# Attention mask sum moved from GpSimd and VectorE to TensorE matmuls into PSUM banks 0–3, with bf16 mask operands, a bf16 identity and renumbered constant counts

A Trainium2 kernel in raw Bass, reviewed for correctness before it was run.

## The reference

~~~python
import numpy as np
import jax
import jax.numpy as jnp
def _softmax(x, axis=-1):
    return jax.nn.softmax(x, axis=axis)
def _gelu(x):
    return jax.nn.gelu(x, approximate=True)
def _silu(x):
    return jax.nn.silu(x)
def _sigmoid(x):
    return jax.nn.sigmoid(x)
def _layernorm(x, axis=-1, eps=1e-05):
    m = jnp.mean(x, axis=axis, keepdims=True)
    v = jnp.var(x, axis=axis, keepdims=True)
    return (x - m) / jnp.sqrt(v + eps)
def _scatter_add(tgt, idx, src, axis=0):
    return tgt.at[idx].add(src)
def _segment_sum(src, seg, n):
    return jax.ops.segment_sum(src, seg, n)
kernel_name = 'mk_xattn_ffn_d1_seqx_r8_1d90e1'
def setup_inputs(seed: int=0):
    np.random.seed(seed)
    _w = jnp.asarray
    def _rec_inputs():
        import jax
        import jax.numpy as jnp
        _rk = jax.random.key(seed)
        x = 0.5 + 0.2887 * jax.random.normal(jax.random.fold_in(_rk, 1), (4, 256, 256), jnp.float32)
        _lenS = 256 - jax.random.randint(jax.random.fold_in(_rk, 7), (4,), 0, max(1, 256 // 4) + 1, jnp.int32)
        _lenS2 = 256 - jax.random.randint(jax.random.fold_in(_rk, 8), (4,), 0, max(1, 256 // 4) + 1, jnp.int32)
        _ctx_512P = jax.random.normal(jax.random.fold_in(_rk, 11), (4, 16, 64), jnp.float32)
        _ctx_512c = jax.random.dirichlet(jax.random.fold_in(_rk, 511), 0.3 * jnp.ones((16,), jnp.float32), (4, 256))
        _ctx_512t = jnp.einsum('bsk,bkd->bsd', _ctx_512c, _ctx_512P)
        _ctx_512t = _ctx_512t * jax.lax.rsqrt(jnp.mean(jnp.square(_ctx_512t)) + 1e-12) * 0.953939
        ctx_512 = 7.22013e-05 + 1.00017 * (_ctx_512t + 0.3 * jax.random.normal(jax.random.fold_in(_rk, 611), (4, 256, 64), jnp.float32))
        _validS = jnp.arange(256)[None, :] < _lenS[:, None]
        _validS2 = jnp.arange(256)[None, :] < _lenS2[:, None]
        _causal = jnp.tril(jnp.ones((256, 256), dtype=bool))
        mask_SxS2_bk1 = jnp.broadcast_to(_validS2[0:1, :], (256, 256))
        mask_BxS2_bf0 = jnp.logical_not(jnp.ones((4, 256), dtype=bool))
        return (x, ctx_512, mask_SxS2_bk1, mask_BxS2_bf0)
    x, ctx_512, mask_SxS2_bk1, mask_BxS2_bf0 = _rec_inputs()
    def _L0_xattn_setup():
        import jax, jax.numpy as jnp
        import numpy as np
        B, S, H = (8, 256, 64)
        key = jax.random.key(seed)
        kq, kk, kqc, kwq, kwk = jax.random.split(key, 5)
        q = jax.random.normal(kq, (B, S, H), dtype=jnp.float32)
        k = jax.random.normal(kk, (B, S, H), dtype=jnp.float32)
        qc_score = jax.random.uniform(kqc, (B, S, S), dtype=jnp.float32)
        attn_mask = jnp.triu(jnp.ones((S, S), dtype=bool), k=1)
        key_padding_mask = jnp.zeros((B, S), dtype=bool)
        scale = 1.0 / np.sqrt(H)
        Wq = jax.random.normal(kwq, (H, H), dtype=jnp.float32) * scale
        Wk = jax.random.normal(kwk, (H, H), dtype=jnp.float32) * scale
        bq = jnp.zeros((H,), dtype=jnp.float32)
        bk = jnp.zeros((H,), dtype=jnp.float32)
        return {'q': q, 'k': k, 'attn_mask': attn_mask, 'key_padding_mask': key_padding_mask, 'qc_score': qc_score, 'Wq': Wq, 'bq': bq, 'Wk': Wk, 'bk': bk}
    _L0_xattn_all = _L0_xattn_setup()
    _L0_xattn_in = {k: v for k, v in _L0_xattn_all.items() if k in ('Wq', 'bq', 'Wk', 'bk')}
    del _L0_xattn_all
    def _L0_ffn_setup():
        import jax, jax.numpy as jnp
        import numpy as np
        B, T, D, E, F, K, ND = (2, 32, 256, 64, 64, 4, 4)
        H = F * K
        N_SHARED = 2
        key = jax.random.key(seed)
        ks = jax.random.split(key, 12)
        s = lambda k, shape: jax.random.normal(k, shape, jnp.float32) * 0.02
        x = jax.random.normal(ks[0], (B, T, D), jnp.float32)
        Wr = s(ks[1], (E, D))
        router_bias = jnp.zeros((E,), jnp.float32)
        affinity = s(ks[2], (E, ND))
        te_W1 = s(ks[3], (D // 2, D))
        te_b1 = jnp.zeros((D // 2,), jnp.float32)
        te_W2 = s(ks[4], (ND, D // 2))
        te_b2 = jnp.zeros((ND,), jnp.float32)
        Wg = s(ks[5], (E, D, F))
        Wu = s(ks[6], (E, D, F))
        Wd = s(ks[7], (E, F, D))
        Sg = s(ks[8], (N_SHARED, D, H))
        Su = s(ks[9], (N_SHARED, D, H))
        Sd = s(ks[10], (N_SHARED, H, D))
        return dict(x=x, Wr=Wr, router_bias=router_bias, affinity=affinity, te_W1=te_W1, te_b1=te_b1, te_W2=te_W2, te_b2=te_b2, Wg=Wg, Wu=Wu, Wd=Wd, Sg=Sg, Su=Su, Sd=Sd)
    _L0_ffn_all = _L0_ffn_setup()
    _L0_ffn_in = {k: v for k, v in _L0_ffn_all.items() if k in ('Wr', 'router_bias', 'affinity', 'te_W1', 'te_b1', 'te_W2', 'te_b2', 'Wg', 'Wu', 'Wd', 'Sg', 'Su', 'Sd')}
    del _L0_ffn_all
    return {'x': x, 'ctx_512': ctx_512, 'mask_SxS2_bk1': mask_SxS2_bk1, 'mask_BxS2_bf0': mask_BxS2_bf0, 'L0_xattn_Wq': _L0_xattn_in['Wq'], 'L0_xattn_bq': _L0_xattn_in['bq'], 'L0_xattn_Wk': _L0_xattn_in['Wk'], 'L0_xattn_bk': _L0_xattn_in['bk'], 'L0_ffn_Wr': _L0_ffn_in['Wr'], 'L0_ffn_router_bias': _L0_ffn_in['router_bias'], 'L0_ffn_affinity': _L0_ffn_in['affinity'], 'L0_ffn_te_W1': _L0_ffn_in['te_W1'], 'L0_ffn_te_b1': _L0_ffn_in['te_b1'], 'L0_ffn_te_W2': _L0_ffn_in['te_W2'], 'L0_ffn_te_b2': _L0_ffn_in['te_b2'], 'L0_ffn_Wg': _L0_ffn_in['Wg'], 'L0_ffn_Wu': _L0_ffn_in['Wu'], 'L0_ffn_Wd': _L0_ffn_in['Wd'], 'L0_ffn_Sg': _L0_ffn_in['Sg'], 'L0_ffn_Su': _L0_ffn_in['Su'], 'L0_ffn_Sd': _L0_ffn_in['Sd']}
def reference(x, ctx_512, mask_SxS2_bk1, mask_BxS2_bf0, L0_xattn_Wq, L0_xattn_bq, L0_xattn_Wk, L0_xattn_bk, L0_ffn_Wr, L0_ffn_router_bias, L0_ffn_affinity, L0_ffn_te_W1, L0_ffn_te_b1, L0_ffn_te_W2, L0_ffn_te_b2, L0_ffn_Wg, L0_ffn_Wu, L0_ffn_Wd, L0_ffn_Sg, L0_ffn_Su, L0_ffn_Sd):
    import jax
    import jax.numpy as jnp
    def _L0_xattn_ref(q, k, attn_mask, key_padding_mask, qc_score, Wq, bq, Wk, bk):
        import jax, jax.numpy as jnp
        import numpy as np
        B, S, H = (8, 256, 64)
        qp = jnp.einsum('bsh,oh->bso', q, Wq) + bq
        kp = jnp.einsum('bth,oh->bto', k, Wk) + bk
        scaling = jnp.asarray(float(H) ** (-0.5), dtype=qp.dtype)
        scores = jnp.einsum('bsh,bth->bst', qp, kp) * scaling
        scores = scores * qc_score
        mask = attn_mask[None, :, :] | key_padding_mask[:, None, :]
        scores = jnp.where(mask, -jnp.inf, scores)
        return jax.nn.softmax(scores, axis=-1)
    def _L0_ffn_ref(x, Wr, router_bias, affinity, te_W1, te_b1, te_W2, te_b2, Wg, Wu, Wd, Sg, Su, Sd):
        import jax, jax.numpy as jnp
        import numpy as np
        B, T, D, E, F, K, ND = (2, 32, 256, 64, 64, 4, 4)
        H = F * K
        N_SHARED = 2
        b, t, d = x.shape
        n = b * t
        flat = x.reshape(n, d)
        xm = x.mean(axis=1)
        h1 = jax.nn.gelu(xm @ te_W1.T + te_b1, approximate=False)
        task_dist = jax.nn.softmax(h1 @ te_W2.T + te_b2, axis=-1)
        dom = task_dist @ affinity.T
        logits = (flat @ Wr.T).reshape(b, t, E) + 0.5 * dom[:, None, :]
        logits = logits.reshape(n, E)
        scores = jax.nn.softmax(logits, axis=-1)
        _, topk_idx = jax.lax.top_k(logits + router_bias, K)
        topk_scores = jnp.take_along_axis(scores, topk_idx, axis=-1)
        topk_scores = topk_scores / (topk_scores.sum(-1, keepdims=True) + 1e-08)
        combine = jnp.zeros((n, E), x.dtype).at[jnp.arange(n)[:, None], topk_idx].add(topk_scores)
        g = jnp.einsum('nd,edf->enf', flat, Wg)
        u = jnp.einsum('nd,edf->enf', flat, Wu)
        h = jax.nn.silu(g) * u
        hw = h * combine.T[:, :, None]
        out = jnp.einsum('enf,efd->nd', hw, Wd)
        for i in range(Sg.shape[0]):
            sh = jax.nn.silu(flat @ Sg[i]) * (flat @ Su[i])
            out = out + sh @ Sd[i]
        return out.reshape(b, t, d)
    x = x + _L0_xattn_ref(ctx_512, ctx_512, mask_SxS2_bk1, mask_BxS2_bf0, _layernorm(x, axis=-1), L0_xattn_Wq, L0_xattn_bq, L0_xattn_Wk, L0_xattn_bk)
    x = x + _L0_ffn_ref(_layernorm(x, axis=-1), L0_ffn_Wr, L0_ffn_router_bias, L0_ffn_affinity, L0_ffn_te_W1, L0_ffn_te_b1, L0_ffn_te_W2, L0_ffn_te_b2, L0_ffn_Wg, L0_ffn_Wu, L0_ffn_Wd, L0_ffn_Sg, L0_ffn_Su, L0_ffn_Sd)
    return x
_drawn_inputs = setup_inputs
def setup_inputs(seed=0):
    import zlib
    import numpy as np
    out = dict(_drawn_inputs(seed))
    spreads = {'L0_xattn_bq': (0.0, 0.8),
     'L0_xattn_bk': (0.0, 0.8),
     'L0_ffn_router_bias': (0.0, 0.8),
     'L0_ffn_te_b1': (0.0, 2.0),
     'L0_ffn_te_b2': (0.0, 2.0)}
    factors = {'L0_ffn_Wr': 7.691,
     'L0_ffn_affinity': 8.0,
     'L0_ffn_te_W1': 182.265,
     'L0_ffn_te_W2': 8.0,
     'L0_ffn_Wg': 7.189,
     'L0_ffn_Wu': 7.097,
     'L0_ffn_Wd': 7.109,
     'L0_ffn_Sg': 6.796,
     'L0_ffn_Su': 6.7,
     'L0_ffn_Sd': 6.72}
    for name, (base, spread) in spreads.items():
        noise = np.random.default_rng([zlib.crc32(name.encode()), seed]).standard_normal(out[name].shape)
        drawn = base * np.exp(spread * noise) if base else spread * noise
        out[name] = jnp.asarray(drawn.astype(out[name].dtype))
    for name, factor in factors.items():
        out[name] = (out[name] * factor).astype(out[name].dtype)
    return out
~~~

## The kernel before

This version passed the check below.

Parts that the change does not touch are left out, as marked.

~~~python
from contextlib import ExitStack
import concourse.bass as bass
from concourse import mybir
F32 = mybir.dt.float32
F16 = mybir.dt.float16
BF16 = mybir.dt.bfloat16
I32 = mybir.dt.int32
U32 = mybir.dt.uint32
U8 = mybir.dt.uint8
ALU = mybir.AluOpType
ACT = mybir.ActivationFunctionType
AX = mybir.AxisListType
P = 128
B, S, D = 4, 256, 256
H = 64
E, F, K, ND = 64, 64, 4, 4
NSH, HSH = 2, 256
N = B * S
NT = N // P
TPB = S // P
DC = D // P
HB = P // 2
NP = E // 2
MAXOV = 64
SLOTS = (NP + MAXOV) * P
STEP = N
NJ = NT * K
GJ = 2 * K
BIG = 1e30
SENTINEL = -3e38
CHOSEN = 3e38
ROUND = 12582912.0
SKIP = 5001.0
EPS = 1e-5
U = 4
HEAD = 2
XB = 4
YB = 4
GU_LAG, D_LAG = 1, 3
LG_BANK = (4, 6)
NC = 8
EARLY = 2
NR = NJ // GJ
def build_xattn_moe(nc, x, proj, amask, kmask, router, task, b2, rbias, shared, wgu, wd, out):
    z_dram = nc.dram_tensor("z_rows", (N, D), F32, kind="Internal").ap()
    y_dram = nc.dram_tensor("y_slots", (SLOTS, D), I32, kind="Internal").ap()
    with ExitStack() as ctx:
        def sb(name, shape, dt=F32):
            return ctx.enter_context(nc.sbuf_tensor(name, shape, dt))
        def sem(name):
            return ctx.enter_context(nc.semaphore(name))
# ... lines 52 to 54 left out
        sgu_sb = shared_sb[:, 0:NSH * 2 * DC * HSH].rearrange("p (i g c h) -> p i g c h", i=NSH, g=2, c=DC)
        sd_sb = shared_sb[:, NSH * 2 * DC * HSH:].rearrange("p (q d) -> p q d", d=D)
        proj_sb = sb("proj_sb", [P, N + 2 * H + 2])
        router_sb = sb("router_sb", [P, DC * E + DC * P + ND + 1])
        wr_sb = router_sb[:, 0:DC * E].rearrange("p (c e) -> p c e", c=DC)
        te1_sb = router_sb[:, DC * E:DC * (E + P)].rearrange("p (c j) -> p c j", c=DC)
        te2_sb = router_sb[:, DC * (E + P):DC * (E + P) + ND]
        b1_sb = router_sb[:, DC * (E + P) + ND:]
        aff_sb = sb("aff_sb", [ND, E])
        b2_sb = sb("b2_sb", [B, ND])
        rb_sb = sb("rb_sb", [P, E])
        amask_sb = sb("amask_sb", [P, TPB, S], U8)
        kmask_sb = sb("kmask_sb", [P, B * S], U8)
        xs = sb("xs", [P, NT, D])
        z = sb("z", [P, NT, D])
        zT = sb("zT", [P, DC, N])
        hsh = sb("hsh", [P, NSH * DC, N])
        qc = hsh[:, 0:2, :].rearrange("p a n -> p (a n)").rearrange("p (i d) -> p i d", d=D)
        mb = hsh[:, 2:4, :].rearrange("p a (b s) -> p a b s", b=B)
        qkT = sb("qkT", [P, 2, N])
        sgu_v = qkT[:, :, :].rearrange("p a (r n) -> p a r n", r=2)
        sc = sb("sc", [P, 2, TPB, S])
        kneg = z[:, 0:B, :].rearrange("p b t -> p (b t)")
        aneg = z[:, B:B + TPB, :]
        xg = sb("xg", [P, XB, D])
        xgT = sb("xgT", [P, 2, DC, P])
        sg = sb("sg", [P, 2, F])
        hh = sb("hh", [P, 2, 2, F])
        hT = sb("hT", [P, 2, P])
        ysb = sb("ysb", [P, YB, D])
        hh2 = sb("hh2", [P, 2, P])
        tok_now = sb("tok_now", [P, XB], U32)
        ident = sb("ident", [P, P])
        ones_bf = sb("ones_bf", [P, P], BF16)
        tri = sb("tri", [P, P], BF16)
        tri_less = sb("tri_less", [E, E], BF16)
        lanes = sb("lanes", [P, P, GJ], F16)
        pair_lanes = sb("pair_lanes", [P, P, GJ], F16)
        e_step = sb("e_step", [1, E], BF16)
        tok_no = sb("tok_no", [P, NT])
        st = sb("st", [P, NT, 6])
        mv1 = sb("mv1", [P, NT, 2])
        mv2 = sb("mv2", [P, NT, 2])
        rstd1 = sb("rstd1", [P, NT])
        rstd2 = sb("rstd2", [P, NT])
        nmr1 = sb("nmr1", [P, NT])
        nmr2 = sb("nmr2", [P, NT])
# ... lines 102 to 142 left out
        turns = sb("turns", [1, 2], I32)
        pick = sb("pick", [P, NJ])
        junk = z[:, 0, :].rearrange("p (n e) -> p n e", e=E)
        zden = sb("zden", [P, 3, NT])
        wgt = sb("wgt", [P, NJ])
        pb = [ctx.enter_context(nc.psum_tensor(f"pb{i}", [P, 512], F32)) for i in range(8)]
        ld_proj, ld_mask, ld_router = sem("ld_proj"), sem("ld_mask"), sem("ld_router")
        ld_task, ld_b2, ld_rb, ld_shared, ld_kmask = sem("ld_task"), sem("ld_b2"), sem("ld_rb"), sem("ld_shared"), sem("ld_kmask")
        ld_x = [sem(f"ld_x{b}") for b in range(B)]
        ld_gu = [sem(f"ld_gu{n}") for n in range(8)]
        ld_d = [sem(f"ld_d{n}") for n in range(4)]
        step_ok = sem("step_ok")
        const_ok, warm_ok, aneg_ok, mask_ok = sem("const_ok"), sem("warm_ok"), sem("aneg_ok"), sem("mask_ok")
        proj_ps, qk_sb = sem("proj_ps"), sem("qk_sb")
        stat1, mv1_ok, var1, rstd1_ok, nmr1_ok, qc_ok = sem("stat1"), sem("mv1_ok"), sem("var1"), sem("rstd1_ok"), sem("nmr1_ok"), sem("qc_ok")
        score_ps, score_x, score_m, nmax_ok, exp_ok = (sem("score_ps"), sem("score_x"), sem("score_m"), sem("nmax_ok"), sem("exp_ok"))
        keep_ok, rinv_ok, x1_ok = sem("keep_ok"), sem("rinv_ok"), sem("x1_ok")
        stat2, mv2_ok, var2, rstd2_ok, nmr2_ok, z_ok = (
            sem("stat2"), sem("mv2_ok"), sem("var2"), sem("rstd2_ok"), sem("nmr2_ok"), sem("z_ok"))
        z_out = sem("z_out")
        zT_ps, zT_sb = sem("zT_ps"), sem("zT_sb")
        h1_ps, h1_ok, tl_ps, task_dve, task_exp, td_ps, tdT_ok = (
            sem("h1_ps"), sem("h1_ok"), sem("tl_ps"), sem("task_dve"), sem("task_exp"), sem("td_ps"), sem("tdT_ok"))
        logit_ps, lb_ok, top_ok, cut_ok, marked_ok, chosen_ok = (
            sem("logit_ps"), sem("lb_ok"), sem("top_ok"), sem("cut_ok"), sem("marked_ok"), sem("chosen_ok"))
# ... lines 168 to 200 left out
            for s in range(NP + HEAD * U):
                step(head(s), s % U, s - s % U - NP, s)
            n_turns, end = counts()
            with eng.Fori(HEAD, n_turns) as turn:
                for k in range(U):
                    step(lambda lag: (False, turn * U + (k - lag), (k - lag) % U, turn * U + (k - lag - (k - lag) % U)), k, turn * U, None)
            for k in range(lags - 1):
                step(lambda lag: (False, end + (k - lag), (k - lag) % U, end + (k - lag - (k - lag) % U)) if k < lag else None, k, end, None)
            return end
        @block.sync
        def _(sp):
            sp.dma_start(proj_sb[0:H, :], proj).then_inc(ld_proj, 16)
            sp.dma_start(xs[:, 0:TPB, :], x_rows(x, 0)).then_inc(ld_x[0], 16)
            sp.dma_start(kmask_sb[:, :], kmask.partition_broadcast(P)).then_inc(ld_kmask, 16)
            sp.dma_start(amask_sb[:, :, :], amask.rearrange("(c p) t -> p c t", p=P)).then_inc(ld_mask, 16)
            for b in range(1, B):
                sp.dma_start(xs[:, TPB * b:TPB * (b + 1), :], x_rows(x, b)).then_inc(ld_x[b], 16)
            sp.dma_start(router_sb[:, :], router).then_inc(ld_router, 16)
            sp.dma_start(aff_sb[:, :], task).then_inc(ld_task, 16)
            sp.dma_start(b2_sb[:, :], b2.partition_broadcast(B)).then_inc(ld_b2, 16)
            sp.dma_start(rb_sb[:, :], rbias.partition_broadcast(P)).then_inc(ld_rb, 16)
            sp.dma_start(shared_sb[:, :], shared).then_inc(ld_shared, 16)
            def load_weights(n):
                sp.dma_start(wgu_sb[:, 8 * n:8 * (n + 1), :, :].rearrange("p e c f -> p e (c f)"),
                             wgu[8 * n:8 * (n + 1), :, :].rearrange("e p n -> p e n")).then_inc(ld_gu[n], 16)
                if n % 2 == 0:
# ... lines 227 to 231 left out
            for b in range(B):
                sp.wait_ge(z_ok, TPB * (b + 1))
                sp.dma_start(x_rows(z_dram, b), z[:, TPB * b:TPB * (b + 1), :]).then_inc(z_out, 16)
                load_weights(4 + b)
            for t in range(NP):
                sp.wait_ge(y_sb, t + 1)
                sp.dma_start(y_dram[t * P:(t + 1) * P, :], ysb[:, t % YB, :].bitcast(I32)).then_inc(y_out[t % YB], 16)
            n_turns = turn_count(sp)
            with sp.Fori(0, n_turns) as turn:
                for k in range(U):
                    sp.wait_ge(y_sb, turn * U + (NP + k + 1))
                    sp.dma_start(y_dram[bass.ds((turn * U + (NP + k)) * P, P), :],
                                 ysb[:, k % YB, :].bitcast(I32)).then_inc(y_out[k % YB], 16)
            for i in range(NT):
                sp.wait_ge(mixed, (i + 1) * K)
                sp.wait_ge(shared_in, i + 1)
                sp.dma_start(out[i * P:(i + 1) * P, :], xs[:, i, :]).then_inc(out_ok, 16)
            sp.wait_ge(out_ok, 16 * NT)
        @block.gpsimd
        def _(pool):
            g = nc.gpsimd
            g.memset(mhalf[:, :], -0.5).then_inc(const_ok, 1)
            g.memset(warm[:, :], 0.0).then_inc(warm_ok, 1)
            g.memset(ident[:, :], 0.0).then_inc(const_ok, 1)
            g.memset(ones_bf[:, :], 1.0).then_inc(const_ok, 1)
            g.iota(lanes[:, :, :], [[1, P], [0, GJ]], base=0, channel_multiplier=0, allow_small_or_imprecise_dtypes=True).then_inc(const_ok, 1)
            g.iota(tok_no[:, :], [[P, NT]], base=1, channel_multiplier=1, allow_small_or_imprecise_dtypes=True).then_inc(const_ok, 1)
            g.iota(e_step[:, :], [[STEP, E]], base=0, channel_multiplier=0, allow_small_or_imprecise_dtypes=True).then_inc(step_ok, 1)
            pool.wait_ge(const_ok, 3)
            g.affine_select(out=ident[:, :], in_=ident[:, :], compare_op=ALU.not_equal, fill=1.0, base=0,
                            pattern=[[-1, P]], channel_multiplier=1).then_inc(const_ok, 1)
            g.affine_select(out=tri[:, :], in_=ones_bf[:, :], compare_op=ALU.is_ge, fill=0.0, base=0,
                            pattern=[[1, P]], channel_multiplier=-1).then_inc(const_ok, 1)
            g.memset(tri_less[:, :], float(P)).then_inc(const_ok, 1)
            pool.wait_ge(const_ok, 8)
            g.affine_select(out=tri_less[:, :], in_=tri_less[:, :], compare_op=ALU.is_gt, fill=0.0, base=0,
                            pattern=[[1, E]], channel_multiplier=-1).then_inc(const_ok, 1)
            def add_masks(b):
                if b == 0:
                    pool.wait_ge(aneg_ok, 1)
                    pool.wait_ge(mask_ok, 1)
                g.tensor_tensor(mb[:, :, b, :], aneg, kneg[:, b * S:(b + 1) * S].unsqueeze(1).broadcast_to([P, TPB, S]),
                                ALU.add).then_inc(mask_ok, 1)
            for b in range(B):
                t = slice(TPB * b, TPB * (b + 1))
                pool.wait_ge(var1, b + 1)
                g.tensor_tensor(rstd1[:, t], veps[:, 0, t], mhalf[:, t], ALU.pow).then_inc(rstd1_ok, 1)
                if b >= 1:
                    add_masks(b - 1)
            add_masks(B - 1)
            g.iota(pair_lanes[:, :, :], [[STEP, 2], [1, HB], [0, GJ]], base=0, channel_multiplier=0,
                   allow_small_or_imprecise_dtypes=True).then_inc(step_ok, 1)
            for b in range(B):
                pool.wait_ge(var2, b + 1)
                t = slice(TPB * b, TPB * (b + 1))
                g.tensor_tensor(rstd2[:, t], veps[:, 1, t], mhalf[:, t], ALU.pow).then_inc(rstd2_ok, 1)
            pool.wait_ge(lmax_ok, 1)
            g.tensor_tensor(logit[:, :, :], logit[:, :, :], lmax[:, :].unsqueeze(2).broadcast_to([P, NT, E]),
                            ALU.subtract).then_inc(lsub_ok, 1)
            pool.wait_ge(z_out, 16 * B)
            pool.wait_ge(zeroed, 1)
            pool.wait_ge(tok_step, 3)
            for t in range(NP):
                n = t % XB
                if t >= XB:
                    pool.wait_ge(xT_ps, t - XB + 1)
                g.indirect_dma_start(xg[:, n, :], None, z_dram, bass.IndirectOffsetOnAxis(ap=tok[:, t:t + 1], axis=0),
                                     bounds_check=N - 1, oob_is_err=False).then_inc(got[n], 16)
            tile_no = ctx.enter_context(pool.register("tile_no"))
            pool.reg_mov(tile_no, 1)
            def gather(k):
                pool.wait_ge(tok_set, tile_no)
                pool.reg_add(tile_no, tile_no, 1)
                n = k % XB
                g.indirect_dma_start(xg[:, n, :], None, z_dram, bass.IndirectOffsetOnAxis(ap=tok_now[:, n:n + 1], axis=0),
                                     bounds_check=N - 1, oob_is_err=False).then_inc(got[n], 16)
            for k in range(U):
                pool.wait_ge(xT_ps, NP + k - XB + 1)
                gather(k)
            n_turns = turn_count(pool)
# ... lines 312 to 314 left out
            for n in range(YB):
                pool.wait_ge(y_out[n], n_turns * (16 * U // YB) + 16 * NP // YB)
            last_row = n_turns * (U * P) + (NP * P - 1)
            pool.wait_ge(slotf, 5)
            for j in range(NJ):
                if j >= NC:
                    pool.wait_ge(mixed, j - NC + 1)
                g.indirect_dma_start(z[:, j % NC, :].bitcast(I32), None, y_dram,
                                     bass.IndirectOffsetOnAxis(ap=slot_i[:, 0, j:j + 1].bitcast(U32), axis=0),
                                     bounds_check=last_row, oob_is_err=False).then_inc(back[j % NC], 16)
        def evac_zT(act, b):
            act.wait_ge(zT_ps, b + 1)
            for c in range(DC):
                nc.scalar.activation(zT[:, c, b * S:(b + 1) * S], pb[b][:, c * S:(c + 1) * S], ACT.Identity,
                                     accum_out=zsum[:, c, b:b + 1]).then_inc(zT_sb, 1)
        @block.scalar
        def _(act):
            a = nc.scalar
            for blk in range(2):
                if blk == 1:
                    act.wait_ge(ld_mask, 16)
                    a.activation(aneg, amask_sb[:, :, :], ACT.Identity, scale=-BIG).then_inc(aneg_ok, 1)
                act.wait_ge(proj_ps, blk + 1)
                for w in range(2):
                    a.activation(qkT[0:H, w, blk * 512:(blk + 1) * 512], pb[blk][w * H:(w + 1) * H, :], ACT.Identity,
                                 bias=proj_sb[0:H, N + 2 * H + w:N + 2 * H + w + 1]).then_inc(qk_sb, 1)
            def centre(b):
                act.wait_ge(nmr1_ok, b + 1)
                for i in range(TPB * b, TPB * (b + 1)):
                    a.activation(qc[:, i, :], xs[:, i, :], ACT.Identity, bias=nmr1[:, i:i + 1], scale=rstd1[:, i:i + 1]).then_inc(qc_ok, 1)
            def normalise(b):
                act.wait_ge(nmr2_ok, b + 1)
                for c in range(TPB):
                    i = TPB * b + c
                    a.activation(z[:, i, :], xs[:, i, :], ACT.Identity, bias=nmr2[:, i:i + 1], scale=rstd2[:, i:i + 1]).then_inc(z_ok, 1)
            centre(0)
            centre(1)
            for b in range(B):
                for c in range(TPB):
                    i = TPB * b + c
                    act.wait_ge(nmax_ok, b + 1)
                    a.activation(sc[:, b % 2, c, :], sc[:, b % 2, c, :], ACT.Exp, bias=nmax[:, i:i + 1],
                                 accum_out=ssum[:, i:i + 1]).then_inc(exp_ok, 1)
# ... lines 358 to 361 left out
                if b >= 2:
                    evac_zT(act, b - 2)
            act.wait_ge(warm_ok, 1)
            a.activation(warm[:, 1:2], warm[:, 0:1], ACT.Gelu)
            normalise(B - 1)
            evac_zT(act, B - 2)
            evac_zT(act, B - 1)
            act.wait_ge(h1_ps, 1)
            a.activation(h1[:, :], pb[5][:, 0:B], ACT.Gelu, bias=b1_sb, scale=1.0 / S).then_inc(h1_ok, 1)
            act.wait_ge(task_dve, 3)
            a.activation(tl[:, 1, :], tl[:, 0, :], ACT.Exp, bias=ts_[:, 1:2], accum_out=ts_[:, 2:3]).then_inc(task_exp, 1)
            for half in range(2):
                act.wait_ge(lb_ok, 2 + half)
                a.activation(logit[:, 4 * half:4 * half + 4, :],
                             pb[LG_BANK[half]][:, 0:4 * E].rearrange("p (i e) -> p i e", e=E), ACT.Identity).then_inc(logit_sb, 1)
            act.wait_ge(lsub_ok, 1)
            a.activation(logit[:, :, :], logit[:, :, :], ACT.Exp).then_inc(lexp_ok, 1)
            def unit(n):
                act.wait_ge(unit_ps, n + 1)
                if n >= 2:
                    act.wait_ge(unit_h, n - 1)
                bank = 2 * (n % 2)
                a.activation(sgu_v[:, 0, n % 2, :], pb[bank][:, :], ACT.Silu).then_inc(unit_sb, 1)
                if n < EARLY:
                    a.activation(sgu_v[:, 1, n % 2, :], pb[bank + 1][:, :], ACT.Identity).then_inc(unit_sb, 1)
            def value(r, tiles, base):
                n = r % 2
                act.wait_ge(onehot, 2 * (base + r) + 1)
                if base + r >= 2:
                    act.wait_ge(listed, base + r - 1)
                for c in range(GJ // K):
                    i = r * GJ // K + c
                    a.activation(oh_val[:, n, 0:tiles, c * K:(c + 1) * K], oh_tile[:, n, 0:tiles, c * K:(c + 1) * K], ACT.Identity,
                                 scale=tok_no[:, i:i + 1]).then_inc(valued, 1)
            unit(0)
            for r in range(NR):
# ... lines 398 to 400 left out
            def step(which, k, first, s):
                tile = which(1)
                if tile:
                    pair, q, m, r = tile
                    n = m % 2
                    act.wait_ge(gu_ps, q + 1 if pair else q + (NP + 1))
                    if not pair or q >= 2:
                        act.wait_ge(h_ok, q - 1 if pair else q + (NP - 1))
                    a.activation(sg[:, n, :], pb[2 + n][:, 0:F], ACT.Silu).then_inc(silu_ok, 1)
                tile = which(2)
                if tile:
                    pair, q, m, r = tile
                    n = m % 2
                    at = q if pair else q + NP
                    act.wait_ge(hT_ps, at + 1)
                    if not pair or q >= 2:
                        act.wait_ge(y_ps, at - 1)
                    a.activation(hT[:, n, :], pb[7][:, 0:P], ACT.Identity).then_inc(hT_sb, 1)
                tile = which(3)
                if tile:
                    pair, q, m, r = tile
                    n = m % YB
                    act.wait_ge(y_ps, q + 1 if pair else q + (NP + 1))
                    if pair and q >= YB:
                        act.wait_ge(y_out[n], 16 * (q // YB))
                    elif not pair:
                        act.wait_ge(y_out[n], r * (16 // YB) + 16 * NP // YB)
                    a.activation(ysb[:, n, :], pb[4 + m % 2][:, 0:D], ACT.Identity).then_inc(y_sb, 1)
                if s in (2, 4, 6, 8):
                    value((s - 2) // 2, MAXOV, NR)
# ... lines 431 to 434 left out
        def _(dve):
# ... lines 436 to 440 left out
            def stats(b):
# ... lines 442 to 448 left out
                dve.wait_ge(mv1_ok, TPB * (b + 1))
                v.tensor_scalar(veps[:, 0, t], mv1[:, t, 1], EPS, None, ALU.add).then_inc(var1, 1)
            def shift1(b):
                t = slice(TPB * b, TPB * (b + 1))
                dve.wait_ge(rstd1_ok, b + 1)
                v.scalar_tensor_tensor(nmr1[:, t], mv1[:, t, 0], -1.0, rstd1[:, t], ALU.mult, ALU.mult).then_inc(nmr1_ok, 1)
            def scores(b):
                sl = sc[:, b % 2, :, :]
                dve.wait_ge(score_ps, b + 1)
                dve.wait_ge(qc_ok, TPB * (b + 1))
                if b >= 2:
                    dve.wait_ge(x1_ok, TPB * (b - 1))
                v.scalar_tensor_tensor(sl, pb[4 + b][:, :].rearrange("p (c t) -> p c t", c=TPB), float(H) ** -0.5,
                                       qc[:, TPB * b:TPB * (b + 1), :], ALU.mult, ALU.mult).then_inc(score_x, 1)
                dve.wait_ge(score_x, b + 1)
                dve.wait_ge(mask_ok, 2 + b)
                for c in range(TPB):
                    i = TPB * b + c
                    v.tensor_tensor_reduce(sc[:, b % 2, c, :], sc[:, b % 2, c, :], mb[:, c, b, :], 1.0, SENTINEL,
                                           ALU.add, ALU.max, smax[:, i:i + 1]).then_inc(score_m, 1)
                t = slice(TPB * b, TPB * (b + 1))
                dve.wait_ge(score_m, TPB * (b + 1))
                v.tensor_scalar(nmax[:, t], smax[:, t], -1.0, None, ALU.mult).then_inc(nmax_ok, 1)
            def finish(b):
                t = slice(TPB * b, TPB * (b + 1))
                dve.wait_ge(exp_ok, TPB * (b + 1))
                v.scalar_tensor_tensor(skeep[:, t], smax[:, t], -0.5 * BIG, ssum[:, t], ALU.is_gt, ALU.mult).then_inc(keep_ok, 1)
                dve.wait_ge(keep_ok, b + 1)
                v.reciprocal(rinv[:, t], skeep[:, t]).then_inc(rinv_ok, 1)
                dve.wait_ge(rinv_ok, b + 1)
                for c in range(TPB):
                    i = TPB * b + c
                    v.scalar_tensor_tensor(xs[:, i, :], sc[:, b % 2, c, :], rinv[:, i:i + 1], xs[:, i, :],
                                           ALU.mult, ALU.add).then_inc(x1_ok, 1)
                for c in range(TPB):
                    i = TPB * b + c
                    dve.wait_ge(x1_ok, i + 1)
                    v.bn_stats(st[:, i, :], xs[:, i, :]).then_inc(stat2, 1)
                for c in range(TPB):
                    i = TPB * b + c
                    dve.wait_ge(stat2, i + 1)
                    v.bn_aggr(mv2[:, i, :], st[:, i, :]).then_inc(mv2_ok, 1)
                dve.wait_ge(mv2_ok, TPB * (b + 1))
                v.tensor_scalar(veps[:, 1, t], mv2[:, t, 1], EPS, None, ALU.add).then_inc(var2, 1)
            def shift2(b):
                t = slice(TPB * b, TPB * (b + 1))
                dve.wait_ge(rstd2_ok, b + 1)
                v.scalar_tensor_tensor(nmr2[:, t], mv2[:, t, 0], -1.0, rstd2[:, t], ALU.mult, ALU.mult).then_inc(nmr2_ok, 1)
            stats(0)
            dve.wait_ge(ld_kmask, 16)
            v.tensor_scalar(kneg[:, :], kmask_sb[:, :], -BIG, None, ALU.mult).then_inc(mask_ok, 1)
            stats(1)
            shift1(0)
            stats(2)
            shift1(1)
            stats(3)
            scores(0)
            shift1(2)
            scores(1)
            shift1(3)
            finish(0)
            for b in range(2, B):
                scores(b)
                if b == 2:
                    dve.wait_ge(mask_ok, 1 + B)
                shift2(b - 2)
                finish(b - 1)
            shift2(B - 2)
            finish(B - 1)
            shift2(B - 1)
            v.memset(lb[:, :, E:E + 4], SENTINEL).then_inc(lb_ok, 1)
            dve.wait_ge(tl_ps, 1)
            dve.wait_ge(ld_b2, 16)
            v.tensor_tensor(tl[:, 0, :], pb[5][0:B, 16:16 + ND], b2_sb[:, :], ALU.add).then_inc(task_dve, 1)
            dve.wait_ge(task_dve, 1)
            v.tensor_reduce(ts_[:, 0:1], tl[:, 0, :], AX.X, ALU.max).then_inc(task_dve, 1)
            dve.wait_ge(task_dve, 2)
            v.tensor_scalar(ts_[:, 1:2], ts_[:, 0:1], -1.0, None, ALU.mult).then_inc(task_dve, 1)
            dve.wait_ge(task_exp, 1)
            v.reciprocal(ts_[:, 3:4], ts_[:, 2:3]).then_inc(task_dve, 1)
            dve.wait_ge(task_dve, 4)
            v.tensor_scalar(tl[:, 2, :], tl[:, 1, :], ts_[:, 3:4], 0.5, ALU.mult, ALU.mult).then_inc(task_dve, 1)
            dve.wait_ge(td_ps, 1)
            v.tensor_copy(tdT[:, :], pb[5][0:ND, 32:32 + B]).then_inc(tdT_ok, 1)
            dve.wait_ge(ld_rb, 16)
            for half in range(2):
                own = slice(4 * half, 4 * half + 4)
                dve.wait_ge(logit_ps, half + 1)
                v.tensor_tensor(lb[:, own, 0:E], pb[LG_BANK[half]][:, 0:4 * E].rearrange("p (i e) -> p i e", e=E),
                                rb_sb[:, :].unsqueeze(1).broadcast_to([P, 4, E]), ALU.add).then_inc(lb_ok, 1)
                dve.wait_ge(lb_ok, half + 2)
                for i in range(4 * half, 4 * half + 4):
                    v.max(top8[:, i, :], lb[:, i, :]).then_inc(top_ok, 1)
            for half in range(2):
                dve.wait_ge(top_ok, 4 * half + 4)
                v.memset(top8[:, 4 * half:4 * half + 4, K:8], SENTINEL).then_inc(cut_ok, 1)
            for half in range(2):
                dve.wait_ge(cut_ok, half + 1)
# ... lines 547 to 554 left out
            def codes():
                dve.wait_ge(rank_ps, 1)
                v.tensor_tensor(slotmap[:, :, :], pb[7][:, :].rearrange("p (i e) -> p i e", e=E), chosen[:, :, :], ALU.mult).then_inc(code_ok, 1)
                dve.wait_ge(code_ok, 1)
                for i in range(NT):
                    v.max(code8[:, i, :], slotmap[:, i, :]).then_inc(code8_ok, 1)
                dve.wait_ge(code8_ok, NT)
                v.tensor_scalar(code_i[:, 0, :].rearrange("p (i k) -> p i k", k=K), code8[:, :, 0:K], -1.0, None, ALU.add).then_inc(code_step, 1)
                dve.wait_ge(code_step, 1)
                v.tensor_scalar(code_i[:, 1, :], code_i[:, 0, :], 2 * STEP - 1, None, ALU.bitwise_and).then_inc(code_step, 1)
# ... lines 565 to 567 left out
                dve.wait_ge(code_step, 4)
            def one_hot(r, tiles, lane_no, base, tile_0):
                n, cols = r % 2, slice(r * GJ, (r + 1) * GJ)
                if base + r >= 2:
                    dve.wait_ge(listed, base + r - 1)
                    dve.wait_ge(valued, 2 * (base + r - 1))
                v.tensor_tensor(oh_tile[:, n, 0:tiles, :], lanes[:, tile_0:tile_0 + tiles, :],
                                slot_h[:, 1, cols].unsqueeze(1).broadcast_to([P, tiles, GJ]), ALU.is_equal).then_inc(onehot, 1)
                v.tensor_tensor(oh_lane[:, n, :, :], lane_no[:, :, :],
                                slot_h[:, 0, cols].unsqueeze(1).broadcast_to([P, P, GJ]), ALU.is_equal).then_inc(onehot, 1)
            def tokens(dst, src, tiles, rounds, step):
                dve.wait_ge(listed, rounds)
                v.tensor_scalar(empty[:, 0:tiles], src, 0.0, SKIP, ALU.is_equal, ALU.mult).then_inc(tok_step, 1)
                dve.wait_ge(tok_step, step + 1)
                v.scalar_tensor_tensor(dst, src, -1.0, empty[:, 0:tiles], ALU.add, ALU.add).then_inc(tok_step, 1)
# ... lines 583 to 671 left out
            def step(which, k, first, s):
# ... lines 673 to 706 left out
                if s == 9:
                    dve.wait_ge(lexp_ok, 1)
                    dve.wait_ge(z_out, 16 * B)
                    v.tensor_reduce(zden[:, 0, :], logit[:, :, :], AX.X, ALU.add).then_inc(w_step, 1)
                if s == 11:
                    tokens(tok_over[:, 0:MAXOV], pb[6][:, 192:192 + MAXOV], MAXOV, 2 * NR, 3)
# ... lines 713 to 723 left out
            def add_choice(j):
# ... lines 725 to 730 left out
                v.scalar_tensor_tensor(xs[:, i, :], z[:, j % NC, :], wgt[:, j:j + 1], xs[:, i, :],
                                       ALU.mult, ALU.add).then_inc(mixed, 1)
            def add_shared(i):
                dve.wait_ge(down_ps, i + 1)
                dve.wait_ge(mixed, min(K * (i + 1), NJ - 1))
                v.tensor_tensor(xs[:, i, :], pb[4 + i % 4][:, 0:D], xs[:, i, :], ALU.add).then_inc(shared_in, 1)
            unit(EARLY)
            unit(EARLY + 1)
# ... lines 739 to 745 left out
                    add_choice(j)
                if EARLY + 2 + i < len(units):
                    unit(EARLY + 2 + i)
                if 2 <= i < NT - 1:
                    add_shared(i - 2)
        @block.tensor
        def _(pe):
            t = nc.tensor
            pe.wait_ge(ld_proj, 16)
            for blk in range(2):
                t.matmul(pb[blk][:, :], proj_sb[0:H, N:N + 2 * H], proj_sb[0:H, blk * 512:(blk + 1) * 512],
                         start=True, stop=True).then_inc(proj_ps, 1)
            for b in range(B):
                pe.wait_ge(qk_sb, 2 * (b // 2 + 1))
                for c in range(TPB):
                    q0 = b * S + c * P
                    ins = t.matmul(pb[4 + b][:, c * S:(c + 1) * S], qkT[0:H, 0, q0:q0 + P], qkT[0:H, 1, b * S:(b + 1) * S],
                                   start=True, stop=True)
                ins.then_inc(score_ps, 1)
            pe.wait_ge(const_ok, 9)
            def logits(b):
                pe.wait_ge(zT_sb, DC * (b + 1))
                if b == 0:
                    pe.wait_ge(ld_router, 16)
                if b % 2 == 0:
                    pe.wait_ge(score_x, LG_BANK[b // 2] - 3)
                for c in range(TPB):
                    i = TPB * b + c
                    for h in range(DC):
                        t.matmul(pb[LG_BANK[b // 2]][:, i % 4 * E:(i % 4 + 1) * E], zT[:, h, i * P:(i + 1) * P], wr_sb[:, h, :],
                                 start=(i % 4 == 0 and h == 0), stop=False, skip_group_check=True)
            def unit(n, g, halves=(0, 1)):
# ... lines 778 to 804 left out
            pe.wait_ge(h1_ok, 1)
            t.matmul(pb[5][0:B, 16:16 + ND], h1[:, :], te2_sb, start=True, stop=True).then_inc(tl_ps, 1)
            logits(B - 1)
            pe.wait_ge(task_dve, 5)
# ... lines 809 to 854 left out
            def step(which, k, first, s):
# ... lines 856 to 921 left out
                if tile:
# ... lines 923 to 930 left out
                    t.matmul(pb[4 + n][:, 0:D], hT[:, n, :],
                             wd_sb[:, q, :] if pair else wd_sb[:, bass.ds(d_of[k], 1), :].rearrange("p o d -> p (o d)"),
                             start=True, stop=True).then_inc(y_ps, 1)
                if s in (4, 6, 8, 10):
                    list_tokens((s - 4) // 2, MAXOV, NR, 192)
                if s == 10:
                    pe.wait_ge(cmp_ok, 2)
                    t.matmul(pb[6][:, 320:320 + MAXOV], ones_bf[0:E, :], cmp[:, :], start=True, stop=True,
                             skip_group_check=True).then_inc(expert_ps, 1)
            gu_of, d_of = [None] * U, [None] * U
            last_gu = [ctx.enter_context(pe.register(f"last_gu{n}")) for n in range(D_LAG - GU_LAG)]
# ... lines 942 to 965 left out
def kernel(x, ctx_512, mask_SxS2_bk1, mask_BxS2_bf0, L0_xattn_Wq, L0_xattn_bq, L0_xattn_Wk, L0_xattn_bk,
           L0_ffn_Wr, L0_ffn_router_bias, L0_ffn_affinity, L0_ffn_te_W1, L0_ffn_te_b1, L0_ffn_te_W2,
           L0_ffn_te_b2, L0_ffn_Wg, L0_ffn_Wu, L0_ffn_Wd, L0_ffn_Sg, L0_ffn_Su, L0_ffn_Sd):
    import numpy as np
    import concourse.bacc as bacc
    from concourse.bass_utils import run_bass_kernel_spmd
    def by_feature(w):
        return w.reshape(P, DC, -1)
    sgu = np.stack([np.stack([by_feature(L0_ffn_Sg[i]), by_feature(L0_ffn_Su[i])], 1) for i in range(NSH)], 1)
    sd = L0_ffn_Sd.reshape(NSH * DC, P, D).transpose(1, 0, 2)
    arrays = {
        "x": x.reshape(N, D),
        "proj": np.concatenate([ctx_512.reshape(N, H).T, L0_xattn_Wq.T, L0_xattn_Wk.T,
                                L0_xattn_bq[:, None], L0_xattn_bk[:, None]], 1),
        "amask": mask_SxS2_bk1,
        "kmask": mask_BxS2_bf0.reshape(B * S),
        "router": np.concatenate([by_feature(L0_ffn_Wr.T).reshape(P, -1), by_feature(L0_ffn_te_W1.T).reshape(P, -1),
                                  L0_ffn_te_W2.T, L0_ffn_te_b1[:, None]], 1),
        "task": L0_ffn_affinity.T,
        "b2": L0_ffn_te_b2,
        "rbias": L0_ffn_router_bias,
        "shared": np.concatenate([sgu.reshape(P, -1), sd.reshape(P, -1)], 1),
        "wgu": np.stack([L0_ffn_Wg.reshape(E, P, DC, F), L0_ffn_Wu.reshape(E, P, DC, F)], 3).reshape(E, P, -1),
        "wd": L0_ffn_Wd,
    }
    arrays = {k: np.ascontiguousarray(v) for k, v in arrays.items()}
    nc = bacc.Bacc("TRN2", target_bir_lowering=False, num_devices=1)
    aps = {k: nc.dram_tensor(f"in_{k}", v.shape, mybir.dt.from_np(v.dtype), kind="ExternalInput").ap() for k, v in arrays.items()}
    out = nc.dram_tensor("out", (N, D), F32, kind="ExternalOutput").ap()
# ... lines 995 to 998 left out
~~~

## The change

The attention and key-padding masks were added on GpSimd into an SBUF tensor borrowed from `hsh`, with their scaled forms borrowed from `z`. This version scales both masks to bf16 on ScalarE. TensorE then sums them in PSUM bank `pb[b]`: an identity matmul carries the attention mask, and a four-row matmul broadcasts batch `b`'s key mask over all rows. VectorE reads that bank directly in the add-and-max step, which frees GpSimd and VectorE of the mask work and removes the aliases.

~~~diff
--- before.py
+++ after.py
@@ -63,20 +63,19 @@
         aff_sb = sb("aff_sb", [ND, E])
         b2_sb = sb("b2_sb", [B, ND])
         rb_sb = sb("rb_sb", [P, E])
         amask_sb = sb("amask_sb", [P, TPB, S], U8)
-        kmask_sb = sb("kmask_sb", [P, B * S], U8)
+        kmask_sb = sb("kmask_sb", [B, S], U8)
+        am_bf = sb("am_bf", [P, TPB, S], BF16)
+        km_bf = sb("km_bf", [B, S], BF16)
         xs = sb("xs", [P, NT, D])
         z = sb("z", [P, NT, D])
         zT = sb("zT", [P, DC, N])
         hsh = sb("hsh", [P, NSH * DC, N])
         qc = hsh[:, 0:2, :].rearrange("p a n -> p (a n)").rearrange("p (i d) -> p i d", d=D)
-        mb = hsh[:, 2:4, :].rearrange("p a (b s) -> p a b s", b=B)
         qkT = sb("qkT", [P, 2, N])
         sgu_v = qkT[:, :, :].rearrange("p a (r n) -> p a r n", r=2)
         sc = sb("sc", [P, 2, TPB, S])
-        kneg = z[:, 0:B, :].rearrange("p b t -> p (b t)")
-        aneg = z[:, B:B + TPB, :]
         xg = sb("xg", [P, XB, D])
         xgT = sb("xgT", [P, 2, DC, P])
         sg = sb("sg", [P, 2, F])
         hh = sb("hh", [P, 2, 2, F])
@@ -85,8 +84,9 @@
         hh2 = sb("hh2", [P, 2, P])
         tok_now = sb("tok_now", [P, XB], U32)
         ident = sb("ident", [P, P])
         ones_bf = sb("ones_bf", [P, P], BF16)
+        ident_bf = sb("ident_bf", [P, P], BF16)
         tri = sb("tri", [P, P], BF16)
         tri_less = sb("tri_less", [E, E], BF16)
         lanes = sb("lanes", [P, P, GJ], F16)
         pair_lanes = sb("pair_lanes", [P, P, GJ], F16)
@@ -151,9 +151,9 @@
         ld_x = [sem(f"ld_x{b}") for b in range(B)]
         ld_gu = [sem(f"ld_gu{n}") for n in range(8)]
         ld_d = [sem(f"ld_d{n}") for n in range(4)]
         step_ok = sem("step_ok")
-        const_ok, warm_ok, aneg_ok, mask_ok = sem("const_ok"), sem("warm_ok"), sem("aneg_ok"), sem("mask_ok")
+        const_ok, warm_ok, mask_bf, mask_ps = sem("const_ok"), sem("warm_ok"), sem("mask_bf"), sem("mask_ps")
         proj_ps, qk_sb = sem("proj_ps"), sem("qk_sb")
         stat1, mv1_ok, var1, rstd1_ok, nmr1_ok, qc_ok = sem("stat1"), sem("mv1_ok"), sem("var1"), sem("rstd1_ok"), sem("nmr1_ok"), sem("qc_ok")
         score_ps, score_x, score_m, nmax_ok, exp_ok = (sem("score_ps"), sem("score_x"), sem("score_m"), sem("nmax_ok"), sem("exp_ok"))
         keep_ok, rinv_ok, x1_ok = sem("keep_ok"), sem("rinv_ok"), sem("x1_ok")
@@ -209,10 +209,10 @@
             return end
         @block.sync
         def _(sp):
             sp.dma_start(proj_sb[0:H, :], proj).then_inc(ld_proj, 16)
+            sp.dma_start(kmask_sb[:, :], kmask).then_inc(ld_kmask, 16)
             sp.dma_start(xs[:, 0:TPB, :], x_rows(x, 0)).then_inc(ld_x[0], 16)
-            sp.dma_start(kmask_sb[:, :], kmask.partition_broadcast(P)).then_inc(ld_kmask, 16)
             sp.dma_start(amask_sb[:, :, :], amask.rearrange("(c p) t -> p c t", p=P)).then_inc(ld_mask, 16)
             for b in range(1, B):
                 sp.dma_start(xs[:, TPB * b:TPB * (b + 1), :], x_rows(x, b)).then_inc(ld_x[b], 16)
             sp.dma_start(router_sb[:, :], router).then_inc(ld_router, 16)
@@ -253,33 +253,27 @@
             g.memset(mhalf[:, :], -0.5).then_inc(const_ok, 1)
             g.memset(warm[:, :], 0.0).then_inc(warm_ok, 1)
             g.memset(ident[:, :], 0.0).then_inc(const_ok, 1)
             g.memset(ones_bf[:, :], 1.0).then_inc(const_ok, 1)
+            g.memset(ident_bf[:, :], 0.0).then_inc(const_ok, 1)
             g.iota(lanes[:, :, :], [[1, P], [0, GJ]], base=0, channel_multiplier=0, allow_small_or_imprecise_dtypes=True).then_inc(const_ok, 1)
             g.iota(tok_no[:, :], [[P, NT]], base=1, channel_multiplier=1, allow_small_or_imprecise_dtypes=True).then_inc(const_ok, 1)
             g.iota(e_step[:, :], [[STEP, E]], base=0, channel_multiplier=0, allow_small_or_imprecise_dtypes=True).then_inc(step_ok, 1)
-            pool.wait_ge(const_ok, 3)
+            pool.wait_ge(const_ok, 4)
+            g.affine_select(out=ident_bf[:, :], in_=ident_bf[:, :], compare_op=ALU.not_equal, fill=1.0, base=0,
+                            pattern=[[-1, P]], channel_multiplier=1).then_inc(const_ok, 1)
             g.affine_select(out=ident[:, :], in_=ident[:, :], compare_op=ALU.not_equal, fill=1.0, base=0,
                             pattern=[[-1, P]], channel_multiplier=1).then_inc(const_ok, 1)
             g.affine_select(out=tri[:, :], in_=ones_bf[:, :], compare_op=ALU.is_ge, fill=0.0, base=0,
                             pattern=[[1, P]], channel_multiplier=-1).then_inc(const_ok, 1)
             g.memset(tri_less[:, :], float(P)).then_inc(const_ok, 1)
-            pool.wait_ge(const_ok, 8)
+            pool.wait_ge(const_ok, 10)
             g.affine_select(out=tri_less[:, :], in_=tri_less[:, :], compare_op=ALU.is_gt, fill=0.0, base=0,
                             pattern=[[1, E]], channel_multiplier=-1).then_inc(const_ok, 1)
-            def add_masks(b):
-                if b == 0:
-                    pool.wait_ge(aneg_ok, 1)
-                    pool.wait_ge(mask_ok, 1)
-                g.tensor_tensor(mb[:, :, b, :], aneg, kneg[:, b * S:(b + 1) * S].unsqueeze(1).broadcast_to([P, TPB, S]),
-                                ALU.add).then_inc(mask_ok, 1)
             for b in range(B):
                 t = slice(TPB * b, TPB * (b + 1))
                 pool.wait_ge(var1, b + 1)
                 g.tensor_tensor(rstd1[:, t], veps[:, 0, t], mhalf[:, t], ALU.pow).then_inc(rstd1_ok, 1)
-                if b >= 1:
-                    add_masks(b - 1)
-            add_masks(B - 1)
             g.iota(pair_lanes[:, :, :], [[STEP, 2], [1, HB], [0, GJ]], base=0, channel_multiplier=0,
                    allow_small_or_imprecise_dtypes=True).then_inc(step_ok, 1)
             for b in range(B):
                 pool.wait_ge(var2, b + 1)
@@ -329,12 +323,14 @@
                                      accum_out=zsum[:, c, b:b + 1]).then_inc(zT_sb, 1)
         @block.scalar
         def _(act):
             a = nc.scalar
+            act.wait_ge(ld_kmask, 16)
+            a.activation(km_bf[:, :], kmask_sb[:, :], ACT.Identity, scale=-BIG).then_inc(mask_bf, 1)
             for blk in range(2):
                 if blk == 1:
                     act.wait_ge(ld_mask, 16)
-                    a.activation(aneg, amask_sb[:, :, :], ACT.Identity, scale=-BIG).then_inc(aneg_ok, 1)
+                    a.activation(am_bf[:, :, :], amask_sb[:, :, :], ACT.Identity, scale=-BIG).then_inc(mask_bf, 1)
                 act.wait_ge(proj_ps, blk + 1)
                 for w in range(2):
                     a.activation(qkT[0:H, w, blk * 512:(blk + 1) * 512], pb[blk][w * H:(w + 1) * H, :], ACT.Identity,
                                  bias=proj_sb[0:H, N + 2 * H + w:N + 2 * H + w + 1]).then_inc(qk_sb, 1)
@@ -460,12 +456,12 @@
                     dve.wait_ge(x1_ok, TPB * (b - 1))
                 v.scalar_tensor_tensor(sl, pb[4 + b][:, :].rearrange("p (c t) -> p c t", c=TPB), float(H) ** -0.5,
                                        qc[:, TPB * b:TPB * (b + 1), :], ALU.mult, ALU.mult).then_inc(score_x, 1)
                 dve.wait_ge(score_x, b + 1)
-                dve.wait_ge(mask_ok, 2 + b)
+                dve.wait_ge(mask_ps, b + 1)
                 for c in range(TPB):
                     i = TPB * b + c
-                    v.tensor_tensor_reduce(sc[:, b % 2, c, :], sc[:, b % 2, c, :], mb[:, c, b, :], 1.0, SENTINEL,
+                    v.tensor_tensor_reduce(sc[:, b % 2, c, :], sc[:, b % 2, c, :], pb[b][:, c * S:(c + 1) * S], 1.0, SENTINEL,
                                            ALU.add, ALU.max, smax[:, i:i + 1]).then_inc(score_m, 1)
                 t = slice(TPB * b, TPB * (b + 1))
                 dve.wait_ge(score_m, TPB * (b + 1))
                 v.tensor_scalar(nmax[:, t], smax[:, t], -1.0, None, ALU.mult).then_inc(nmax_ok, 1)
@@ -494,10 +490,8 @@
                 t = slice(TPB * b, TPB * (b + 1))
                 dve.wait_ge(rstd2_ok, b + 1)
                 v.scalar_tensor_tensor(nmr2[:, t], mv2[:, t, 0], -1.0, rstd2[:, t], ALU.mult, ALU.mult).then_inc(nmr2_ok, 1)
             stats(0)
-            dve.wait_ge(ld_kmask, 16)
-            v.tensor_scalar(kneg[:, :], kmask_sb[:, :], -BIG, None, ALU.mult).then_inc(mask_ok, 1)
             stats(1)
             shift1(0)
             stats(2)
             shift1(1)
@@ -508,10 +502,8 @@
             shift1(3)
             finish(0)
             for b in range(2, B):
                 scores(b)
-                if b == 2:
-                    dve.wait_ge(mask_ok, 1 + B)
                 shift2(b - 2)
                 finish(b - 1)
             shift2(B - 2)
             finish(B - 1)
@@ -754,16 +746,30 @@
             pe.wait_ge(ld_proj, 16)
             for blk in range(2):
                 t.matmul(pb[blk][:, :], proj_sb[0:H, N:N + 2 * H], proj_sb[0:H, blk * 512:(blk + 1) * 512],
                          start=True, stop=True).then_inc(proj_ps, 1)
-            for b in range(B):
+            def scores(b):
                 pe.wait_ge(qk_sb, 2 * (b // 2 + 1))
                 for c in range(TPB):
                     q0 = b * S + c * P
                     ins = t.matmul(pb[4 + b][:, c * S:(c + 1) * S], qkT[0:H, 0, q0:q0 + P], qkT[0:H, 1, b * S:(b + 1) * S],
                                    start=True, stop=True)
                 ins.then_inc(score_ps, 1)
-            pe.wait_ge(const_ok, 9)
+            def masks(b):
+                t.matmul(pb[b][:, :], ident_bf[:, :], am_bf[:, :, :].rearrange("p c s -> p (c s)"),
+                         start=True, stop=False, skip_group_check=True)
+                t.matmul(pb[b][:, :].rearrange("p (c s) -> p c s", c=TPB), ident_bf[0:B, b:b + 1].broadcast_to([B, P]),
+                         km_bf[:, :].unsqueeze(1).broadcast_to([B, TPB, S]), start=False, stop=True,
+                         skip_group_check=True).then_inc(mask_ps, 1)
+            scores(0)
+            scores(1)
+            pe.wait_ge(const_ok, 11)
+            pe.wait_ge(mask_bf, 2)
+            masks(0)
+            scores(2)
+            scores(3)
+            for b in range(1, B):
+                masks(b)
             def logits(b):
                 pe.wait_ge(zT_sb, DC * (b + 1))
                 if b == 0:
                     pe.wait_ge(ld_router, 16)
@@ -977,9 +983,9 @@
         "x": x.reshape(N, D),
         "proj": np.concatenate([ctx_512.reshape(N, H).T, L0_xattn_Wq.T, L0_xattn_Wk.T,
                                 L0_xattn_bq[:, None], L0_xattn_bk[:, None]], 1),
         "amask": mask_SxS2_bk1,
-        "kmask": mask_BxS2_bf0.reshape(B * S),
+        "kmask": mask_BxS2_bf0,
         "router": np.concatenate([by_feature(L0_ffn_Wr.T).reshape(P, -1), by_feature(L0_ffn_te_W1.T).reshape(P, -1),
                                   L0_ffn_te_W2.T, L0_ffn_te_b1[:, None]], 1),
         "task": L0_ffn_affinity.T,
         "b2": L0_ffn_te_b2,
~~~

## The check

The check is the build for the chip, then a run in the instruction-level simulator with its race detector on. The run must end, and the outputs must be finite and agree with the reference within bounds. The ways it can end:

A. it passes
B. a data race: two accesses to the same memory (SBUF, PSUM or DRAM) that nothing orders, a PSUM bank conflict among them
C. a semaphore race: a wait that different increments can meet, or an increment or clear that is not ordered with a wait and can change what the wait sees
D. deadlock or hang: instructions wait on each other for ever, whether the build finds the cycle, the simulator stops, or the run times out
E. NaN or inf turns up in an output or on the way
F. wrong values: finite, but they differ from the reference by more than the check allows
G. a read of memory that was never written or still holds another tile's data, or an access out of bounds
H. the build refuses the kernel: no space, an operand or instruction that the hardware rules do not allow, or a check of the builder such as low-precision accumulation
I. the chip stops the program with an error

## The review, before the run

**PSUM banks 0–3.** This is the new sharing and the main risk.
- Banks 0 and 1 first hold the projections, which ScalarE reads. `masks(0)` follows `scores(0)`, whose `pe.wait_ge(qk_sb, 2 * (b // 2 + 1))` waits for 2, so both reads of `pb[0]` are complete.
- `masks(1)` comes after `scores(2)`, which waits for `qk_sb` 4, so `pb[1]` is free. The code shown has no earlier user of banks 2 and 3.
- The next user of `pb[b]` is the `zT` result that `evac_zT` reads. It needs `z(b)`, and the chain behind `z(b)` starts with `dve.wait_ge(score_m, TPB * (b + 1))`. That wait covers both mask reads. From there it runs through `nmax_ok`, `exp_ok`, `x1_ok`, `var2`, `rstd2_ok`, `nmr2_ok` and `z_ok`.
- The shared units use banks 0–3 only after that. `shift2(1)` follows `scores(3)` on VectorE, so any work that needs `z(1)` follows the mask reads of all four batches.
- While VectorE reads bank `b`, TensorE writes only other banks. No bank conflict is found.

**Accumulation.** The first mask matmul has `start=True` over the whole bank and the second has `start=False`. Nothing touches that bank between them. All 128 partitions and 512 columns are written first, so the second matmul adds everywhere. The increment is on the second matmul, and TensorE completes in order.

**Counts.**
- `const_ok`: six increments come before the first wait (`mhalf`, `ident`, `ones_bf`, `ident_bf`, `lanes`, `tok_no`). The wait for 4 covers the `ident_bf` memset.
- Two identity selects, `tri` and the `tri_less` memset bring it to 10, which matches `pool.wait_ge(const_ok, 10)`. The last select makes 11, which TensorE waits for.
- Consumers of `lanes` and `tok_no` come downstream of TensorE work after that wait.
- `mask_bf`: the key mask gives 1 and the attention mask gives 2. TensorE waits for 2.
- `mask_ps`: one per batch, in order 0 to 3. VectorE waits for `b + 1`.

**Deadlock.** ScalarE produces `mask_bf` 2 after two loads and `proj_ps` 1. TensorE issues both projections before it waits for anything of ScalarE's. GpSimd's constants wait on nobody. No cycle is found.

**Removed waits.** The wait `mask_ok, 1 + B` protected `kneg` and `aneg` inside `z`, and those aliases are gone. `mb` no longer occupies `hsh`.

**Layout.** `am_bf[p, c, t]` holds mask row `c*128+p`, and the identity matmul puts it at column `c*S+t`, matching the score bank. The second product is `sum_k ident[k,b]*km[k,s] = km[b,s]`, repeated over `c` by a zero step. Output and moving shapes are both `(2, 256)` in the free dimensions. The host now passes `kmask` as `[4, 256]`, which fits the `[B, S]` tile.

**Operand rules.** Both operands of each mask matmul are bf16, and the output is fp32 and fills exactly one bank. VectorE takes one PSUM input; the Trainium skill's PSUM page forbids only a second. Zero-step stationary and moving patterns are legal in form.

**Numerics.** bf16 rounds -1e30 slightly. Two masks sum to about -2e30, well inside range, and the test against `-0.5 * BIG` still separates masked rows. Unmasked entries add zero.

**Least trusted: SBUF space.** `am_bf` adds 1024 bytes per partition, `km_bf` 512 and `ident_bf` 256, while `kmask_sb` gives back 768. The net growth is 1024 bytes.
- The buffers in view sum to about 192,000 bytes with the weights at 65,536 and 32,768.
- The hidden ones likely add about 19,000, against about 212,992 usable by the skill's SBUF page.
- It probably fits with under 2 KiB to spare, but the hidden allocations prevent proof.

A 0.80, B 0.04, C 0.02, D 0.02, E 0.01, F 0.02, G 0.01, H 0.07, I 0.01
Forecast: A

## The result

The version passed the check. It also gave the right result on a Trainium2 chip.

## Which parts matter

Each of these was run through the same check:

- the change without its part at lines 758 to 981 (from `for b in range(B):`) of the kernel before: deadlocked ("DeadlockException: Deadlock detected! / simulate(): machine quiescent with 44 timeline(s) still parked — deadlock: /   core 0 I-1167: parked on SemWait { wait: SyncWait { sync_type: semaphore, id: 128, ant_name: Some("mask_ps"), wait_mode: sem_ge_imm, wait_value: Some(1), wait_reg: None }, receive_overhead_ns: 7 }")

## Why

The version passed, and it also gave the right result on a chip. Four places carried the risk. The slips named below were not run.

**Reuse of banks 0 and 1.** ScalarE reads the projections out of `pb[0]` and `pb[1]`, with two `qk_sb` increments per bank.
- On TensorE, `masks(0)` follows `scores(0)` and `scores(1)`, which wait for `2 * (b // 2 + 1)` = 2. Both reads of `pb[0]` are then over.
- `masks(1)` follows `scores(2)`, which waits for 4, so `pb[1]` is free as well.
- Issuing `masks(1)` right after `masks(0)` would have lost that order. TensorE could then write `pb[1]` while ScalarE still reads it.

**Two matmuls summed in one bank.** The identity matmul covers all 128 partitions and 512 columns with `start=True`. The key-mask matmul follows with `start=False`, so every element is added to.
- One identity matmul per half, each with `start=True`, would have broken this. The second start clears the written-bits of the whole bank, so the key-mask matmul would overwrite the first half.
- The only increment of `mask_ps` sits on the second matmul, so VectorE never sees the bank half summed.

**Bank reuse after the mask.** `evac_zT` later reads `zT` from `pb[b]`. By then VectorE has passed `dve.wait_ge(score_m, TPB * (b + 1))`, which covers both mask reads. The path onward is `nmax_ok`, `exp_ok`, `x1_ok`, `var2`, `rstd2_ok`, `nmr2_ok`, `z_ok`.

**Counts and progress.**
- On GpSimd, the `ident_bf` memset is the fourth increment of `const_ok` and its select the seventh. The `tri_less` memset is the tenth and its select the eleventh. The waits read 4, 10 and 11.
- Keeping the old 8 would have let the `tri_less` select start with its memset not waited for.
- ScalarE waits for `proj_ps` before it converts the attention mask. TensorE issues both projections, then later waits for `mask_bf` 2, so there is no cycle. With that wait ahead of the projections, ScalarE would wait for `proj_ps` and TensorE for `mask_bf`, for ever.

**The run with a part left out.** Without the part at lines 758 to 981, the simulator stopped on `mask_ps` with wait value 1. The waiter is VectorE at `dve.wait_ge(mask_ps, b + 1)` for `b` = 0. The increment would come from `masks(0)` on TensorE, which that run lacked. This agrees with the code shown, where `masks` alone feeds that semaphore. It says nothing about the order of the mask matmuls or their values, and it left out the `kmask` reshaping on the host too.

**Not settled.** The inputs test the mask layout weakly.
- `mask_BxS2_bf0` is False everywhere, so the key-mask matmul adds only zeros. A wrong column in place of `b:b + 1` would give the same output.
- `mask_SxS2_bk1` repeats one row 256 times, so a wrong row order would also go unseen.

Those points rest on reading: `am_bf[p, c, t]` holds mask row `c*128+p`, and `ident_bf[0:B, b:b + 1]` selects row `b` of `km_bf`. Part of the TensorE code that uses banks 0–3 later lies in lines left out, so for that part there is only the pass and the one chip result.

## On a chip

A simulator pass leaves open the real timing between TensorE's mask writes and VectorE's reads in banks 0–3, and the one right chip result covers only the timing of that run. The Trainium skill's PSUM page says that colliding accesses to one bank and quadrant can return wrong data, near the edge of the overlap even without an error; in the code the order rests on `mask_ps` and the chain behind `score_m`.

## The review in hindsight

The forecast was right. The deciding step was tying each reuse of a bank to a wait value: `qk_sb` 2 before `masks(0)`, `qk_sb` 4 before `masks(1)`, and `score_m` behind the later users of these banks that the shown code lets a reader trace. The recount of `const_ok` to 4, 10 and 11 closed the other place where a slip was likely.

The space worry came to nothing: the kernel built. The net growth of 1024 bytes per partition was worked out correctly; the total was an estimate over hidden allocations.

One real gap: the review derived the mask layout but did not look at the inputs. The line `mask_BxS2_bf0 = jnp.logical_not(jnp.ones((4, 256), dtype=bool))` shows that the key mask is all False, and `jnp.broadcast_to(_validS2[0:1, :], (256, 256))` shows that all rows of the attention mask are equal. A wrong batch column or row order would therefore have passed too.

## What to carry to other kernels

When work moves into PSUM banks that already have users, find for each bank the wait that ends the previous reads and the chain that holds back the next writer. When two matmuls are summed in one bank, let a single start cover the whole region and put the increment on the last matmul. When an instruction joins a counted series, recount every threshold behind it. Before taking a pass as proof of a layout, check whether the input data could tell a wrong layout from a right one.
